# A change to a kernel

A Trainium2 kernel in raw Bass. Each change is traced through the code before it is run; then its result is given, and at the end why.

## The inputs

From the reference program:

~~~python
kernel_name = 'mk_gnn_ffn_d1_gnn_r8_d13a0a'
~~~

The reference program's inputs, by name, type and shape:

~~~text
x: float32 [6250, 256]
src: int32 [206250]
dst: int32 [206250]
edge_type_8: int32 [206250]
node_type_5: int32 [6250]
L0_gnn_basis0: float32 [4, 256, 256]
L0_gnn_comp0: float32 [8, 4]
L0_gnn_root0: float32 [256, 256]
L0_gnn_bias0: float32 [256]
L0_gnn_basis1: float32 [4, 256, 256]
L0_gnn_comp1: float32 [8, 4]
L0_gnn_root1: float32 [256, 256]
L0_gnn_bias1: float32 [256]
L0_gnn_lin_w: float32 [5, 256, 256]
L0_gnn_lin_b: float32 [5, 256]
L0_ffn_gamma: float32 [256]
L0_ffn_beta: float32 [256]
L0_ffn_Wr: float32 [256, 8]
L0_ffn_br: float32 [8]
L0_ffn_W1: float32 [8, 256, 512]
L0_ffn_b1: float32 [8, 512]
L0_ffn_W2: float32 [8, 512, 256]
L0_ffn_b2: float32 [8, 256]
~~~

## The kernel

This version passes the check below. Parts that the changes do not touch are left out, as marked.

~~~python
from contextlib import ExitStack
import math
import concourse.bass as bass
from concourse import mybir
ALU = mybir.AluOpType
ACT = mybir.ActivationFunctionType
AX = mybir.AxisListType
F32 = mybir.dt.float32
BF16 = mybir.dt.bfloat16
I32 = mybir.dt.int32
U32 = mybir.dt.uint32
P = 128
N, D, E, R, NBASIS, TYPES = 6250, 256, 206250, 8, 4, 5
EXPERTS, HID = 8, 512
EPS = 1e-5
HALVES = D // P
# ... lines 17 to 19 left out
BLOCKS = -(-N // BD)
PAIRS = -(-N // P)
# ... lines 22 to 25 left out
RUN = 3
TILES = 18
CAP = TILES * P
EROWS, ECOLS = 125, E // 125
# ... lines 30 to 32 left out
GROUP = 7
GROUPS = PAIRS // GROUP
PARTS = 3
# ... lines 36 to 50 left out
HOT_MAX = R * max(hi - lo for lo, hi in WIN)
class Chain:
    def __init__(self, eng, sem):
        self.eng, self.sem, self.base, self.n = eng, sem, 0, 0
    def begin(self, base):
        self.base, self.n = base, 0
    def link(self, ins):
        self.n += 1
        ins.then_inc(self.sem, 1)
        self.eng.wait_ge(self.sem, self.base + self.n)
def build(nc, x, src, dst, etype, ntype, basis0, comp0, root0, bias0, basis1, comp1, root1, bias1,
          lin_w, lin_b, gamma, beta, Wr, br, W1, b1, W2, b2, out):
    with ExitStack() as ctx:
        def sb(name, shape, dt):
            return ctx.enter_context(nc.sbuf_tensor(name, shape, dt))
        def sem(name):
            return ctx.enter_context(nc.semaphore(name))
# ... lines 68 to 71 left out
        table = [dram("table0", (NPAD, PARTS * D), BF16), dram("table1", (NPAD, PARTS * D), BF16)]
        idx_d = dram("idx_d", (P, BLOCKS, TILES), I32)
        rel_d = dram("rel_d", (P, BLOCKS, TILES), F32)
        inv_d = dram("inv_d", (BLOCKS, SLOTS), F32)
# ... lines 76 to 85 stand in the diff
        linw_sb = sb("linw_sb", [P, TYPES, HALVES, D], F32)
        root_sb = sb("root_sb", [P, HALVES, D], F32)
        wr_sb = sb("wr_sb", [P, HALVES, EXPERTS], F32)
# ... lines 89 to 92 left out
        comp_sb = [small[:, 40:72], sb("comp1_sb", [P, R * NBASIS], F32)[:, :]]
        linb_sb = sb("linb_sb", [TYPES, D], F32)
        b2_sb = sb("b2_sb", [EXPERTS, D], F32)
        br_sb = sb("br_sb", [1, EXPERTS], F32)
# ... lines 97 to 100 left out
        iota8 = sb("iota8", [P, EXPERTS], F32)
        pid = sb("pid", [P, 1], F32)
        hot = sb("hot", [P, 2, HOT_AT[TILES]], BF16)
        idx = sb("idx", [P, 2, TILES], I32)
        rel = sb("rel", [P, 2, TILES], F32)
        inv = sb("inv", [P, 2, SLOTS], F32)
        hcur = sb("hcur", [P, HALVES, P], F32)
        parts = sb("parts", [P, PARTS, D], BF16)
        rest = sb("rest", [P, D], F32)
        xcur = sb("xcur", [P, D], F32)
# ... lines 111 to 121 left out
        xnT = sb("xnT", [P, HALVES, P], F32)
        lg = sb("lg", [P, EXPERTS], F32)
# ... lines 124 to 126 left out
        soft = sb("soft", [P, 4], F32)
        wfull = sb("wfull", [P, 2, EXPERTS], F32)
        wfT = sb("wfT", [EXPERTS, P], F32)
        act = sb("act", [P, 2, HCH, P], F32)
        o = sb("o", [P, D], F32)
        def carve(t, at, n):
            return t[:, at:at + n]
        GW = GROUP * D
        xg = [carve(ffn_w, i * GW, GW).rearrange("p (t d) -> p t d", t=GROUP) for i in range(2)]
        xn = [carve(ffn_w, (2 + i) * GW, GW).rearrange("p (t d) -> p t d", t=GROUP) for i in range(2)]
        grest = carve(ffn_w, 4 * GW, GW).rearrange("p (t d) -> p t d", t=GROUP)
        gparts = [carve(ffn_w, 5 * GW + i * PARTS * GW // 2, PARTS * GW // 2).bitcast(BF16).rearrange(
# ... lines 139 to 143 left out
        grstd = sb("grstd", [P, 2, GROUP], F32)
        gshift = sb("gshift", [P, 2, GROUP], F32)
# ... lines 146 to 153 stand in the diff
        rel_all = hot[:, :, :].rearrange("p a c -> p (a c)").bitcast(F32)[:, 0:BLOCKS * TILES].rearrange(
            "p (b t) -> p b t", t=TILES)
# ... lines 156 to 158 left out
        limit_row = x1[:, 0:BLOCKS]
        before = x1[:, P:P + BLOCKS]
# ... lines 161 to 166 left out
        g_rows = carve(early, 3 * MW, PARTS * D // 2).bitcast(BF16)
# ... lines 168 to 177 left out
        in_window = xg[0].rearrange("p t d -> p (t d)")[:, 0:BLOCKS * TILES].rearrange("p (b t) -> p b t", t=TILES)
        general_i = sb("general_i", [1, 1], I32)
        bank = [ctx.enter_context(nc.psum_tensor(f"bank{i}", [P, 512], F32)) for i in range(8)]
        S = bank[0:2]
        T, T2, C = bank[2], bank[3], bank[4]
# ... lines 183 to 187 left out
        basis_in = [sem(f"basis_in{i}") for i in range(2)]
        ffn_in = sem("ffn_in")
        edges_f = sem("edges_f")
        edges_out = sem("edges_out")
# ... lines 192 to 202 left out
        s_general = sem("s_general")
        tables_out = sem("tables_out")
# ... lines 205 to 211 stand in the diff
        g_var = sem("g_var")
        g_std = sem("g_std")
        ln_var = sem("ln_var")
        ln_std = sem("ln_std")
        margin_done = sem("margin_done")
        tanh_done = sem("tanh_done")
        g_hi = sem("g_hi")
        g_rest = sem("g_rest")
        g_mid = sem("g_mid")
        g_lo = sem("g_lo")
        g_T = sem("g_T")
        g_Tc = sem("g_Tc")
        g_out = [sem(f"g_out{i}") for i in range(2)]
        idx_in = [sem(f"idx_in{i}") for i in range(2)]
        gathered = [sem(f"gathered{k}") for k in range(TILES)]
        used = {k: sem(f"used{k}") for k in range(RUN - 1, TILES, RUN)}
        hot_ready = sem("hot_ready")
        sc_ready = sem("sc_ready")
        tr_done = sem("tr_done")
# ... lines 231 to 275 left out
        def summed(eng, G, h, back=0):
            eng.wait_ge(used[TILES - 1], G * 2 + (START + h + 1 - back))
# ... lines 278 to 281 left out
        x_g = x[0:(GROUPS - 1) * GROUP * P, :].rearrange("(g t p) d -> g p t d", t=GROUP, p=P)
# ... lines 283 to 286 left out
        def _(sp):
            for q in (relu_done, rest_done, o_done, mid_done, lo_done, znT_done, lin_acc, *used.values()):
                sp.sem_inc(q, START)
            for i, a in enumerate((dst, etype, src)):
                sp.dma_start(raw[:, i, :], a.rearrange("(p c) -> p c", p=EROWS)).then_inc(raw_in[i], 16)
            def load_group(i, g):
                if not isinstance(g, int) or g >= 2:
                    sp.wait_ge(g_norm, g - 1)
                if isinstance(g, int) and g == GROUPS - 1:
# ... lines 296 to 299 left out
                else:
                    src_ap = x_g[g] if isinstance(g, int) else x_g[bass.ds(g, 1), :, :, :].rearrange(
                        "a p t d -> (a p) t d")
                    sp.dma_start(xg[i], src_ap).then_inc(xg_in[i], 16)
            load_group(0, 0)
# ... lines 305 to 311 stand in the diff
            sp.dma_start(root_sb[:, :, :], root0.rearrange("(k p) e -> p k e", p=P)).then_inc(weights_in, 16)
            for v, a in ((bias_sb[0], bias0), (bias_sb[1], bias1), (gamma_sb, gamma), (beta_sb, beta)):
                with nc.allow_non_contiguous_dma(reason="256 values once"):
                    sp.dma_start(v, a.rearrange("(k p) -> p k", p=P)).then_inc(weights_in, 16)
            for v, a in zip(comp_sb, (comp0, comp1)):
                sp.dma_start(v, a.rearrange("r b -> (r b)").partition_broadcast(P)).then_inc(weights_in, 16)
            with nc.allow_non_contiguous_dma(reason="4096 values once"):
                sp.dma_start(b1_sb.rearrange("p (e c) -> p e c", e=EXPERTS),
                             b1.rearrange("e (c p) -> p e c", p=P)).then_inc(weights_in, 16)
            sp.dma_start(linb_sb[:, :], lin_b).then_inc(weights_in, 16)
# ... lines 322 to 328 stand in the diff
                sp.wait_ge(g_lo, g + 1)
                dst_ap = tab_g[g] if isinstance(g, int) else tab_g[bass.ds(g, 1), :, :, :].rearrange(
                    "a p t d -> (a p) t d")
                sp.dma_start(dst_ap, gparts[i].rearrange("p t q d -> p t (q d)")).then_inc(g_out[i], 16)
            with sp.Fori(0, (GROUPS - 1) // 2 - 1) as g2:
                for i in range(2):
                    store_group(i, g2 * 2 + i)
                    load_group(i, g2 * 2 + i + 2)
            store_group(0, GROUPS - 3)
            load_group(0, GROUPS - 1)
            store_group(1, GROUPS - 2)
            store_group(0, GROUPS - 1)
# ... lines 341 to 345 left out
            def plain():
                sp.sem_inc(sp_waited, 1)
            def load_edges(h, G, p):
                summed(sp, G, h, back=2)
                plain()
# ... lines 351 to 373 left out
            def store_inv(p):
                sp.wait_ge(sc_ready, p * 2 + 2)
                sp.dma_start(inv_p[bass.ds(p, 1), :, :], inv[0:1, :, :]).then_inc(inv_out, 16)
            with sp.If(general):
                for i in range(2):
                    sp.wait_ge(g_out[i], 16 * (4 - i))
# ... lines 380 to 382 left out
            with sp.Fori(1, PAIRS) as p:
# ... lines 384 to 387 left out
            for i in range(2):
                sp.wait_ge(g_out[i], 16 * (4 - i))
            sp.wait_ge(g_Tc, GROUPS)
# ... lines 391 to 393 left out
                         W2.rearrange("e (c p) d -> p (e c) d", p=P)).then_inc(ffn_in, 16)
            sp.dma_start(linw_sb[:, :, :, :].rearrange("p t k d -> p (t k) d"),
# ... lines 396 to 402 stand in the diff
                sp.dma_start(inv[:, h, :], inv_p[bass.ds(p, 1), h, :].rearrange(
                    "a s -> (a s)").partition_broadcast(P)).then_inc(inv_in[h], 16)
# ... lines 405 to 416 left out
            with sp.Fori(1, PAIRS) as p:
# ... lines 418 to 424 left out
        def _(gp):
            def plain():
                gp.sem_inc(pool_waited, 1)
# ... lines 428 to 434 left out
            gp.iota(limit_row[:, :], [[SLOTS, BLOCKS]], base=0, channel_multiplier=0,
# ... lines 436 to 438 left out
            gp.iota(iota8[:, :], [[1, EXPERTS]], base=0, channel_multiplier=0,
# ... lines 440 to 446 left out
            gp.wait_ge(edges_out, 64)
            gp.indirect_dma_start(out=rows, out_offset=None, in_=key_d[0:E].rearrange("(p c) -> p c", c=ECOLS),
                                  in_offset=bass.IndirectOffsetOnAxis(ap=row_i[0:BLOCKS, 0:1], axis=0)).then_inc(rows_in, 16)
            gp.wait_ge(start_ready, 1)
            for i, a in enumerate((key_d, src_d)):
# ... lines 452 to 470 stand in the diff
                    n = blocks[h]
                    gp.wait_ge(idx_in[h], G * 32 + 32)
                    for k in range(TILES):
                        if k % RUN == 0:
                            gp.wait_ge(used[k + RUN - 1], n)
                            plain()
                        gp.indirect_dma_start(out=slot[:, k, :], out_offset=None, in_=table[layer],
                                              in_offset=bass.IndirectOffsetOnAxis(ap=idx[:, h, k:k + 1], axis=0)).then_inc(gathered[k], 16)
            def general_sums(layer):
# ... lines 480 to 486 left out
                with gp.Fori(0, STEPS) as i:
                    n = i + layer * STEPS
                    gp.wait_ge(edge_idx, n + 1)
                    plain()
# ... lines 491 to 493 left out
                    plain()
                    gp.wait_ge(edge_sum_out, n + 1)
                    plain()
                    gp.indirect_dma_start(out=sums_d, out_offset=bass.IndirectOffsetOnAxis(ap=g_dest, axis=0),
                                          in_=g_sum, in_offset=None, compute_op=ALU.add).then_inc(added, 16)
                    gp.wait_ge(added, n * 16 + 16)
                    plain()
            for i in range(2):
                gp.wait_ge(g_out[i], 16 * (4 - i))
# ... lines 503 to 514 left out
        def _(act_):
            sc = nc.scalar
            def norm_group(i, g):
                act_.wait_ge(g_var, g + 1)
                sc.activation(gvar[:, :], gvar[:, :], ACT.Sqrt, bias=eps_col[:, :]).then_inc(g_std, 1)
                act_.wait_ge(g_stat, g + 1)
                if not isinstance(g, int) or g >= 2:
                    act_.wait_ge(g_Tc, g - 1)
                    act_.wait_ge(g_rest, g - 1)
# ... lines 524 to 526 left out
                last.then_inc(g_norm, 1)
                act_.wait_ge(g_norm, g + 1)
                if not isinstance(g, int) or g >= 2:
                    act_.wait_ge(g_out[i], 8 * (g - i))
                sc.activation(gparts[i][:, :, 0, :], xn[i], ACT.Copy).then_inc(g_hi, 1)
                for j in range(4):
                    n = min(4, 2 * GROUP - 4 * j) // 2
                    act_.wait_ge(g_T, g * 4 + j + 1)
# ... lines 535 to 545 left out
            act_.wait_ge(weights_in, 16 * N_WEIGHTS)
            def relu(layer, G, p):
                act_.wait_ge(tr_done, G + 1)
                if layer == 0:
                    act_.wait_ge(hT_done, p)
                    act_.wait_ge(feat_saved, p)
# ... lines 552 to 555 left out
            def publish(p):
                act_.wait_ge(hT_done, p + 1)
                act_.wait_ge(parts_out, p * 16)
                sc.activation(parts[:, 0, :], T2[:, 0:D], ACT.Copy).then_inc(hi_done, 1)
                act_.wait_ge(rest_done, START + p + 1)
                sc.activation(parts[:, 1, :], rest[:, :], ACT.Copy).then_inc(mid_done, 1)
                act_.wait_ge(lo_done, START + p + 1)
                act_.wait_ge(mid_done, START + p + 1)
                act_.dma_start(tab_p[bass.ds(p, 1), :, :].rearrange("a p d -> (a p) d"),
# ... lines 565 to 567 left out
            with act_.Fori(1, PAIRS) as p:
                relu(0, p, p)
                publish(p)
            def dense(p, n=P):
                act_.wait_ge(out_done, p * 16)
                relu(1, p + PAIRS, p)
                for i in range(2):
                    act_.wait_ge(ln_var, p * 2 + i + 1)
                    sc.activation(std[:, :], mv[:, 1:2], ACT.Sqrt, bias=eps_col[:, :]).then_inc(ln_std, 1)
                act_.wait_ge(znT_done, START + p + 1)
                for k in range(HALVES):
# ... lines 579 to 586 stand in the diff
                        act_.wait_ge(y_ps, p * EXPERTS + e - 1)
                    for c in range(HCH):
# ... lines 589 to 594 stand in the diff
                act_.wait_ge(o_done, START + p + 1)
                act_.dma_start(out[bass.ds(p * P, n), :], o[0:n, :]).then_inc(out_done, 16)
            dense(0)
            with act_.Fori(1, PAIRS - 1) as p:
                dense(p)
            dense(PAIRS - 1, LAST)
            act_.wait_ge(out_done, 16 * PAIRS)
        @block.vector
        def _(dve):
            v = nc.vector
            ch = Chain(dve, s_dve)
            chg = Chain(dve, s_general)
            def plain():
                v.memset(idle[:, :], 0.0)
# ... lines 609 to 619 stand in the diff
            ch.link(v.tensor_scalar(found[B, 0:1], T[B, 0:1], -1.0, 0.0, ALU.add, ALU.max))
            v.tensor_copy(row_i[B, :], found[B, 0:1]).then_inc(row_ready, 1)
            dve.wait_ge(rows_in, 16)
            ch.link(v.tensor_scalar(rows, rows, limit_col[B, 0:1], None, ALU.is_lt))
            ch.link(v.tensor_reduce(found[B, 1:2], rows, AX.X, ALU.add))
# ... lines 625 to 633 stand in the diff
                ch.link(last)
                plain()
                for t in range(GROUP):
                    last = v.bn_aggr(gmv[:, t, :], gstats[:, t, :])
                ch.link(last)
                v.tensor_copy(gvar[:, :], gmv[:, :, 1]).then_inc(g_var, 1)
                dve.wait_ge(g_std, g + 1)
# ... lines 641 to 664 stand in the diff
            for j in range(TILES // 2):
                dve.wait_ge(win_T, j + 1)
                for a in range(2):
# ... lines 668 to 670 left out
                    v.tensor_scalar(rel_all[:, :, k], pb, float(-R * WIN[k][0]), None, ALU.add)
                    last = v.tensor_copy(idx_all[:, :, k], pi)
                last.then_inc(win_copied, 1)
            dve.wait_ge(win_copied, TILES // 2)
            ch.begin(ch.base + ch.n)
            ch.link(v.tensor_scalar(in_window, rel_all, 0.0, None, ALU.is_ge))
            for k in range(TILES):
                last = v.scalar_tensor_tensor(out=in_window[:, :, k], in0=rel_all[:, :, k],
                                              scalar=float(HOT_AT[k + 1] - HOT_AT[k]), in1=in_window[:, :, k],
                                              op0=ALU.is_lt, op1=ALU.mult)
            ch.link(last)
            v.tensor_reduce(found[:, 3:4], in_window, AX.XY, ALU.add).then_inc(matched, 1)
            dve.wait_ge(matched_sum, 1)
            v.tensor_scalar(general_i[:, :], C[0:1, 0:1], float(E), None, ALU.is_lt).then_inc(general_known, 1)
            v.memset(idle[:, :], 0.0).then_inc(tables_ready, 1)
            general = is_general(dve)
            def general_sums(layer):
                dve.wait_ge(below_made, layer + 1)
                with dve.Fori(0, STEPS) as i:
# ... lines 690 to 694 left out
                    chg.link(v.tensor_scalar(same, T[:, 0:P], g_key, None, ALU.is_equal))
                    chg.link(v.tensor_tensor(before_me, same, below, ALU.mult))
                    v.tensor_reduce(g_tmp[:, 0:1], before_me, AX.X, ALU.add).then_inc(same_ready, 1)
                    dve.wait_ge(same_ready, n + 1)
                    v.tensor_scalar(g_tmp[:, 1:2], g_tmp[:, 0:1], 0.5, None, ALU.is_lt)
                    chg.link(v.tensor_tensor(g_tmp[:, 2:3], g_key, spare_row, ALU.subtract))
                    v.scalar_tensor_tensor(out=g_dest, in0=g_tmp[:, 2:3], scalar=g_tmp[:, 1:2], in1=spare_row,
                                           op0=ALU.mult, op1=ALU.add).then_inc(dest_ready, 1)
# ... lines 703 to 719 stand in the diff
                with dve.Else():
                    one_hots_fast(h, G)
            def one_hots_fast(h, G):
                dve.wait_ge(idx_in[h], G * 32 + 32)
                summed(dve, G, h, back=2)
                for k in range(TILES):
# ... lines 726 to 729 left out
            def scale(layer, h, G, p):
                summed(dve, G, h)
                iv = inv[:, h, :]
                if layer == 0:
                    dve.wait_ge(inv_out, p * 16)
                    ch.link(v.tensor_scalar(iv, C[:, :], 1.0, None, ALU.max))
# ... lines 736 to 742 stand in the diff
                        S[k][:, :].rearrange("p (n r) -> p n r", r=R),
                        iv.rearrange("p (n r) -> p n r", r=R), ALU.mult)
                last.then_inc(sc_ready, 1)
            def save(p):
# ... lines 747 to 751 left out
                v.tensor_tensor(rest[:, :], T2[:, 0:D], parts[:, 0, :], ALU.subtract).then_inc(rest_done, 1)
                dve.wait_ge(mid_done, START + p + 1)
                v.tensor_tensor(parts[:, 2, :], rest[:, :], parts[:, 1, :], ALU.subtract).then_inc(lo_done, 1)
            def layer_norm(dst_, src_, count):
                plain()
                ch.link(v.bn_stats(stats[:, :], src_))
                plain()
                v.bn_aggr(mv[:, :], stats[:, :]).then_inc(ln_var, 1)
# ... lines 760 to 771 stand in the diff
                    acc = xcur if j == 0 else x1
                    s = tmask[:, j:j + 1] if j < TYPES else 1.0
                    v.scalar_tensor_tensor(out=x1[:, :], in0=YP[j % 2][:, 0:D], scalar=s, in1=acc[:, :],
                                           op0=ALU.mult, op1=ALU.add).then_inc(lin_acc, 1)
                    dve.wait_ge(lin_acc, START + p * 6 + j + 1)
                dve.wait_ge(znT_done, START + p)
                ch.link(layer_norm(zn[:, :], x1[:, :], p * 2 + 1))
                layer_norm(zn[:, :], zn[:, :], p * 2 + 2).then_inc(zn_done, 1)
            def route(p):
                dve.wait_ge(lg_done, p + 1)
                v.tensor_copy(lg[:, :], T[:, 0:EXPERTS]).then_inc(lg_read, 1)
                dve.wait_ge(lg_read, p + 1)
                plain()
                ch.link(v.max(top[:, :], lg[:, :]))
                plain()
                ch.link(v.max_index(topi[:, :], top[:, :], lg[:, :]))
                v.tensor_copy(topf[:, :], topi[:, 0:2])
                v.tensor_tensor(soft[:, 0:1], top[:, 0:1], top[:, 1:2], ALU.subtract).then_inc(margin_done, 1)
                dve.wait_ge(tanh_done, p + 1)
                v.tensor_scalar(soft[:, 2:3], soft[:, 1:2], 0.5, 0.5, ALU.mult, ALU.add)
                ch.link(v.tensor_scalar(soft[:, 3:4], soft[:, 1:2], -0.5, 0.5, ALU.mult, ALU.add))
                v.tensor_scalar(wfull[:, 0, :], iota8[:, :], topf[:, 0:1], soft[:, 2:3], ALU.is_equal, ALU.mult)
                ch.link(v.tensor_scalar(wfull[:, 1, :], iota8[:, :], topf[:, 1:2], soft[:, 3:4],
# ... lines 795 to 809 stand in the diff
                one_hots(1, g0)
                scale(layer, 0, g0, 0)
# ... lines 812 to 836 stand in the diff
                    assert ch.n == per, ch.n
                ch.begin(base + per * (PAIRS - 2))
                body(PAIRS - 1, more=False)
# ... lines 840 to 845 stand in the diff
            dve.wait_ge(weights_in, 16 * N_WEIGHTS)
# ... lines 847 to 857 stand in the diff
            t = nc.tensor
            pe.wait_ge(s_const, 3)
            pe.wait_ge(s_before, 1)
            t.matmul(T[0:BLOCKS, 0:1], before[0:EROWS, :], ones_f[0:EROWS, 0:1], start=True,
                     stop=True).then_inc(s_count, 1)
            def turn_group(i, g):
                pe.wait_ge(g_norm, g + 1)
                pe.wait_ge(g_Tc, g)
                for j in range(4):
                    n = min(4, 2 * GROUP - 4 * j) // 2
                    for k in range(HALVES):
# ... lines 869 to 875 left out
            with pe.Fori(1, (GROUPS - 1) // 2) as g2:
                for i in range(2):
                    turn_group(i, g2 * 2 + i)
            turn_group(0, GROUPS - 1)
            pe.wait_ge(win_rel, 1)
            for j in range(TILES // 2):
# ... lines 882 to 890 left out
            pe.wait_ge(win_copied, TILES // 2)
# ... lines 892 to 894 left out
            def general_sums(layer):
                with pe.Fori(0, STEPS) as i:
                    n = i + layer * STEPS
                    pe.wait_ge(edge_in, n * 32 + 32)
                    t.matmul(T[:, 0:P], g_key.broadcast_to([P, P]), ident[:, :], start=True,
# ... lines 900 to 902 left out
                    t.matmul(T2[:, D:MCOLS], same, ones_b[:, 0:1], start=True, stop=True)
                    for q in range(PARTS):
# ... lines 905 to 911 stand in the diff
                    for q in range(QUADS):
                        at = slice(q * P, (q + 1) * P)
                        if layer == 0:
                            t.matmul(C[:, at], sums_sb[h][:, q, D:MCOLS].broadcast_to([P, P]), ident[:, :],
                                     start=True, stop=True)
# ... lines 917 to 930 stand in the diff
                                 skip_group_check=True)
                    for f in range(HALVES):
                        for q in range(PARTS):
                            last = t.matmul(S[f][:, R * lo:R * hi],
                                            slot[:, k, q * D + f * P:q * D + (f + 1) * P], oh,
                                            start=(k == 0 and q == 0), stop=(k == TILES - 1 and q == PARTS - 1),
                                            skip_group_check=True)
# ... lines 938 to 944 stand in the diff
                    pe.wait_ge(o_done, START + p)
                for o_ in range(HALVES):
                    n = 0
# ... lines 948 to 957 stand in the diff
                pe.wait_ge(rest_done, START + p)
                for k in range(HALVES):
                    last = t.transpose(T2[:, k * P:(k + 1) * P], hcur[:, k, :], ident[:, :])
                last.then_inc(hT_done, 1)
            def typed(p):
                pe.wait_ge(relu_done, START + p + (PAIRS + 1))
                pe.wait_ge(mask_done, p + 1)
                for j in range(TYPES + 1):
                    if j >= 2:
                        pe.wait_ge(lin_acc, START + p * 6 + (j - 1))
                    Y = YP[j % 2][:, 0:D]
                    if j < TYPES:
                        t.matmul(Y, hcur[:, 0, :], linw_sb[:, j, 0, :], start=True, stop=False)
                        last = t.matmul(Y, hcur[:, 1, :], linw_sb[:, j, 1, :], start=False, stop=True)
# ... lines 972 to 982 stand in the diff
                t.matmul(T[:, 0:EXPERTS], ones_f[0:1, :], br_sb[:, :], start=False, stop=True).then_inc(lg_done, 1)
                def up(e):
                    if e >= 2:
                        pe.wait_ge(h_act, p * EXPERTS + (e - 1))
                    for c in range(HCH):
                        for k in range(HALVES):
                            last = t.matmul(HP[e % 2][:, c * P:(c + 1) * P], w1_sb[:, e, k, c * P:(c + 1) * P],
                                            xnT[:, k, :], start=(k == 0), stop=(k == HALVES - 1))
                    last.then_inc(h_ps, 1)
                def down(e):
                    pe.wait_ge(h_act, p * EXPERTS + (e + 1))
                    if e >= 2:
                        pe.wait_ge(y_acc, p * EXPERTS + (e - 1))
                    else:
                        pe.wait_ge(lin_acc, START + p * 6 + 6)
                    for c in range(HCH):
                        last = t.matmul(YP[e % 2][:, 0:D], act[:, e % 2, c, :], w2_sb[:, e, c, :],
                                        start=(c == 0), stop=(c == HCH - 1))
                    last.then_inc(y_ps, 1)
                up(0)
                up(1)
                for e in range(EXPERTS):
                    down(e)
                    if e + 2 < EXPERTS:
                        up(e + 2)
                    if e == 1:
                        pe.wait_ge(wf_done, p + 1)
                        t.transpose(T2[0:EXPERTS, 256:256 + P], wfull[:, 0, :], ident[:, :]).then_inc(wfT_ps, 1)
                    if e == 5:
                        pe.wait_ge(wfT_done, p + 1)
                        t.matmul(T[:, 0:D], wfT[:, :], b2_sb[:, :], start=True, stop=True).then_inc(b2_ps, 1)
            pe.wait_ge(g_Tc, GROUPS)
            pe.wait_ge(weights_in, 16 * N_WEIGHTS)
            with pe.If(general):
# ... lines 1017 to 1023 stand in the diff
                aggregate(0, 1, p)
                turn(p - 1)
            transform(0, PAIRS - 1, PAIRS - 1)
            turn(PAIRS - 1)
            with pe.If(general):
# ... lines 1029 to 1046 stand in the diff
        'L0_gnn_lin_b', 'L0_ffn_gamma', 'L0_ffn_beta', 'L0_ffn_Wr', 'L0_ffn_br', 'L0_ffn_W1', 'L0_ffn_b1',
        'L0_ffn_W2', 'L0_ffn_b2']
def kernel(**inputs):
# ... lines 1050 to 1059 left out
    args.append(nc.dram_tensor("out_0_dram", (N, D), _mybir.dt.float32, kind="ExternalOutput").ap())
# ... lines 1061 to 1063 left out
~~~

## The check

Each version is built for the chip and then run in the instruction-level simulator with its race detector on. The run must end, and the outputs must be finite and agree with the reference within bounds. A version can fail by a data race, a semaphore race, a deadlock, NaN or inf, wrong values, a read of memory that it has not written, or a refusal by the build. The simulator fills memory that was never written with NaN and refuses most reads of bytes that still belong to an earlier tile.

## Change 1, to the kernel above

~~~diff
--- before.py
+++ after.py
@@ -76,10 +76,9 @@
         sums_d = dram("sums_d", (MROWS, MCOLS), F32)
         featT = sb("featT", [P, HALVES, NPAD], F32)
         slot = sb("slot", [P, TILES, PARTS * D], BF16)
-        wrel = sb("wrel", [P, R, HALVES, D], F32)
+        basis_sb = sb("basis_sb", [P, NBASIS, HALVES, D], F32)
+        mixed = sb("mixed", [P, NBASIS, HALVES, P], F32)
         scaled = sb("scaled", [P, HALVES, R, P], F32)
-        basis = scaled[:, :, :, :].rearrange("p a r n -> p (a r n)").rearrange(
-            "p (b k e) -> p b k e", b=NBASIS, k=HALVES)
         ffn_w = sb("ffn_w", [P, HALVES * EXPERTS * HID + EXPERTS * HCH * D], F32)
         w1_sb = ffn_w[:, 0:HALVES * EXPERTS * HID].rearrange("p (e k h) -> p e k h", e=EXPERTS, k=HALVES)
         w2_sb = ffn_w[:, HALVES * EXPERTS * HID:].rearrange("p (e c d) -> p e c d", e=EXPERTS, c=HCH)
@@ -146,8 +145,9 @@
         early = slot[:, :, :].rearrange("p t d -> p (t d)").bitcast(F32)
         raw = early[0:EROWS, 0:3 * ECOLS].bitcast(I32).rearrange("p (a c) -> p a c", a=3)
         win = early[0:BLOCKS, 0:2 * CAP].rearrange("p (a c) -> p a c", a=2)
-        late = wrel[:, :, :, :].rearrange("p r k d -> p (r k d)")
-        edge_f = late[0:EROWS, 0:2 * ECOLS].rearrange("p (a c) -> p a c", a=2)
+        late = scaled[:, :, :, :].rearrange("p a r n -> p (a r n)")
+        edge_f = [late[0:EROWS, 0:ECOLS],
+                  basis_sb[:, :, :, :].rearrange("p b k d -> p (b k d)")[0:EROWS, 0:ECOLS]]
         rows = linw_sb[:, :, :, :].rearrange("p t k d -> p (t k d)")[0:BLOCKS, 0:ECOLS]
         idx_all = carve(ffn_w, 5 * GW + PARTS * GW, BLOCKS * TILES).bitcast(I32).rearrange(
             "p (b t) -> p b t", t=TILES)
@@ -205,7 +205,7 @@
         pool_waited = sem("pool_waited")
         sp_waited = sem("sp_waited")
         s_dve = sem("s_dve")
-        s_wrel = sem("s_wrel")
+        mixed_ready = sem("mixed_ready")
         xg_in = [sem(f"xg_in{i}") for i in range(2)]
         g_stat = sem("g_stat")
         g_norm = sem("g_norm")
@@ -305,7 +305,7 @@
             load_group(1, 1)
             sp.wait_ge(edges_f, 2)
             for i, a in enumerate((key_d, src_d)):
-                sp.dma_start(a[0:E].rearrange("(p c) -> p c", p=EROWS), edge_f[:, i, :]).then_inc(edges_out, 16)
+                sp.dma_start(a[0:E].rearrange("(p c) -> p c", p=EROWS), edge_f[i]).then_inc(edges_out, 16)
             sp.wait_ge(s_const, 1)
             for i, a in enumerate((key_d, src_d)):
                 sp.dma_start(a[E:EWINDOWS * CAP].rearrange("(p c) -> p c", p=PADROWS), padt[i]).then_inc(edges_out, 16)
@@ -322,7 +322,9 @@
             sp.dma_start(b2_sb[:, :], b2).then_inc(weights_in, 16)
             sp.dma_start(br_sb[:, :], br.rearrange("(a e) -> a e", a=1)).then_inc(weights_in, 16)
             sp.dma_start(wr_sb[:, :, :], Wr.rearrange("(k p) e -> p k e", p=P)).then_inc(weights_in, 16)
-            sp.dma_start(basis, basis0.rearrange("b (k p) e -> p b k e", p=P)).then_inc(basis_in[0], 16)
+            sp.wait_ge(edges_out, 64)
+            sp.dma_start(basis_sb[:, :, :, :].rearrange("p b k e -> p (b k) e"),
+                         basis0.rearrange("b (k p) e -> p (b k) e", p=P)).then_inc(basis_in[0], 16)
             def store_group(i, g):
                 sp.wait_ge(g_hi, g + 1)
                 sp.wait_ge(g_mid, g + 1)
@@ -396,7 +398,8 @@
                          lin_w.rearrange("t (k p) d -> p (t k) d", p=P)).then_inc(ffn_in, 16)
             sp.wait_ge(tr_done, PAIRS)
             sp.dma_start(root_sb[:, :, :], root1.rearrange("(k p) e -> p k e", p=P)).then_inc(basis_in[1], 16)
-            sp.dma_start(basis, basis1.rearrange("b (k p) e -> p b k e", p=P)).then_inc(basis_in[1], 16)
+            sp.dma_start(basis_sb[:, :, :, :].rearrange("p b k e -> p (b k) e"),
+                         basis1.rearrange("b (k p) e -> p (b k) e", p=P)).then_inc(basis_in[1], 16)
             sp.wait_ge(inv_out, 16 * PAIRS)
             def load_inv(h, G, p):
                 sp.wait_ge(sc_ready, (G * 2 + h) - 1)
@@ -452,19 +455,6 @@
                 gp.indirect_dma_start(out=win[:, i, :], out_offset=None,
                                       in_=a.rearrange("(p c) -> p c", c=CAP),
                                       in_offset=bass.IndirectOffsetOnAxis(ap=start_i[0:BLOCKS, 0:1], axis=1)).then_inc(win_in, 16)
-            def mid(i, g):
-                gp.wait_ge(g_rest, g + 1)
-                gp.wait_ge(g_out[i], 16 * ((g - i) // 2) if isinstance(g, int) else 8 * (g - i))
-                gp.tensor_copy(gparts[i][:, :, 1, :], grest).then_inc(g_mid, 1)
-            mid(0, 0)
-            mid(1, 1)
-            with gp.Fori(1, (GROUPS - 1) // 2) as g2:
-                for i in range(2):
-                    gp.wait_ge(g_rest, g2 * 2 + i + 1)
-                    gp.wait_ge(g_out[i], g2 * 16)
-                    plain()
-                    gp.tensor_copy(gparts[i][:, :, 1, :], grest).then_inc(g_mid, 1)
-            mid(0, GROUPS - 1)
             def gathers(layer, G):
                 blocks = [gp.snap(G * 2 + (START + h)) for h in range(2)]
                 for h in range(2):
@@ -579,8 +569,6 @@
                     last = sc.activation(xnT[:, k, :], T2[:, k * P:(k + 1) * P], ACT.Identity,
                                          bias=beta_sb[:, k:k + 1], scale=gamma_sb[:, k:k + 1])
                 last.then_inc(xnT_done, 1)
-                act_.wait_ge(margin_done, p + 1)
-                sc.activation(soft[:, 1:2], soft[:, 0:1], ACT.Tanh, scale=0.5).then_inc(tanh_done, 1)
                 for e in range(EXPERTS):
                     act_.wait_ge(h_ps, p * EXPERTS + e + 1)
                     if e >= 2:
@@ -589,6 +577,9 @@
                         last = sc.activation(act[:, e % 2, c, :], HP[e % 2][:, c * P:(c + 1) * P], ACT.Gelu,
                                              bias=b1_sb[:, e * HCH + c:e * HCH + c + 1])
                     last.then_inc(h_act, 1)
+                    if e == 0:
+                        act_.wait_ge(margin_done, p + 1)
+                        sc.activation(soft[:, 1:2], soft[:, 0:1], ACT.Tanh, scale=0.5).then_inc(tanh_done, 1)
                     if e == 4:
                         act_.wait_ge(wfT_ps, p + 1)
                         sc.activation(wfT[:, :], T2[0:EXPERTS, 256:256 + P], ACT.Copy).then_inc(wfT_done, 1)
@@ -609,11 +600,11 @@
             dve.wait_ge(s_const, 3)
             for i in range(3):
                 dve.wait_ge(raw_in[i], 16)
-            v.scalar_tensor_tensor(out=edge_f[:, 0, :], in0=raw[:, 0, :], scalar=float(R), in1=raw[:, 1, :],
+            v.scalar_tensor_tensor(out=edge_f[0], in0=raw[:, 0, :], scalar=float(R), in1=raw[:, 1, :],
                                    op0=ALU.mult, op1=ALU.add).then_inc(edges_f, 1)
-            v.tensor_copy(edge_f[:, 1, :], raw[:, 2, :]).then_inc(edges_f, 1)
+            v.tensor_copy(edge_f[1], raw[:, 2, :]).then_inc(edges_f, 1)
             dve.wait_ge(edges_f, 2)
-            v.tensor_scalar(before[0:EROWS, :], limit_row[0:EROWS, :], edge_f[:, 0, 0:1], None,
+            v.tensor_scalar(before[0:EROWS, :], limit_row[0:EROWS, :], edge_f[0][:, 0:1], None,
                             ALU.is_gt).then_inc(s_before, 1)
             dve.wait_ge(s_count, 1)
             B = slice(0, BLOCKS)
@@ -625,9 +616,10 @@
             ch.link(v.scalar_tensor_tensor(out=found[B, 2:3], in0=found[B, 0:1], scalar=float(ECOLS),
                                            in1=found[B, 1:2], op0=ALU.mult, op1=ALU.add))
             v.tensor_copy(start_i[B, :], found[B, 2:3]).then_inc(start_ready, 1)
-            def group(i, g):
+            def group_stats(i, g):
                 dve.wait_ge(xg_in[i], 8 * (g - i) + 16 + (16 if isinstance(g, int) and g == GROUPS - 1 else 0))
-                dve.wait_ge(g_norm, g)
+                if not isinstance(g, int) or g >= 1:
+                    dve.wait_ge(g_norm, g)
                 plain()
                 for t in range(GROUP):
                     last = v.bn_stats(gstats[:, t, :], xg[i][:, t, :])
@@ -641,24 +633,30 @@
                 ch.link(v.reciprocal(grstd[:, i, :], gvar[:, :]))
                 v.scalar_tensor_tensor(out=gshift[:, i, :], in0=gmv[:, :, 0], scalar=-1.0,
                                        in1=grstd[:, i, :], op0=ALU.mult, op1=ALU.mult).then_inc(g_stat, 1)
+            def group_parts(i, g):
                 dve.wait_ge(g_hi, g + 1)
-                dve.wait_ge(g_mid, g)
-                dve.wait_ge(g_lo, g)
+                if not isinstance(g, int) or g >= 1:
+                    dve.wait_ge(g_lo, g)
                 v.tensor_tensor(grest, xn[i], gparts[i][:, :, 0, :], ALU.subtract).then_inc(g_rest, 1)
+                dve.wait_ge(g_rest, g + 1)
+                v.tensor_copy(gparts[i][:, :, 1, :], grest).then_inc(g_mid, 1)
                 dve.wait_ge(g_mid, g + 1)
                 v.tensor_tensor(gparts[i][:, :, 2, :], grest, gparts[i][:, :, 1, :],
                                 ALU.subtract).then_inc(g_lo, 1)
             GL = 3
-            ch0 = ch.n
-            group(0, 0)
-            group(1, 1)
-            assert ch.n == ch0 + 2 * GL
+            group_stats(0, 0)
+            group_stats(1, 1)
+            group_parts(0, 0)
+            ch0 = ch.n - 2 * GL
             with dve.Fori(1, (GROUPS - 1) // 2) as g2:
                 for i in range(2):
                     ch.begin(g2 * (2 * GL) + (ch0 + i * GL))
-                    group(i, g2 * 2 + i)
+                    group_stats(i, g2 * 2 + i)
+                    group_parts(1 - i, g2 * 2 + i - 1)
             ch.begin(ch0 + GL * (GROUPS - 1))
-            group(0, GROUPS - 1)
+            group_stats(0, GROUPS - 1)
+            group_parts(1, GROUPS - 2)
+            group_parts(0, GROUPS - 1)
             dve.wait_ge(win_in, 32)
             v.tensor_scalar(win[:, 0, :], win[:, 0, :], limit_col[B, 0:1], None,
                             ALU.subtract).then_inc(win_rel, 1)
@@ -703,17 +701,19 @@
                     dve.wait_ge(edge_sum, n + 1)
                     v.tensor_copy(g_sum, T2[:, 0:MCOLS]).then_inc(edge_sum_out, 1)
                     assert chg.n == 3
-            def relations(layer):
-                dve.wait_ge(basis_in[layer], 16 * (layer + 1))
-                for b in range(NBASIS):
-                    for r in range(R):
-                        s = comp_sb[layer][:, r * NBASIS + b:r * NBASIS + b + 1]
-                        if b == 0:
-                            last = v.tensor_scalar(wrel[:, r, :, :], basis[:, b, :, :], s, None, ALU.mult)
-                        else:
-                            last = v.scalar_tensor_tensor(out=wrel[:, r, :, :], in0=basis[:, b, :, :], scalar=s,
-                                                          in1=wrel[:, r, :, :], op0=ALU.mult, op1=ALU.add)
-                    ch.link(last) if b < NBASIS - 1 else last.then_inc(s_wrel, 1)
+            def mix_bases(layer, first, last_):
+                for j in range(first, last_):
+                    r, b = divmod(j, NBASIS)
+                    s = comp_sb[layer][:, r * NBASIS + b:r * NBASIS + b + 1]
+                    if r == 0:
+                        ins = v.tensor_scalar(mixed[:, b, :, :], scaled[:, :, r, :], s, None, ALU.mult)
+                    else:
+                        ins = v.scalar_tensor_tensor(out=mixed[:, b, :, :], in0=scaled[:, :, r, :], scalar=s,
+                                                     in1=mixed[:, b, :, :], op0=ALU.mult, op1=ALU.add)
+                    if b == NBASIS - 1 and r < R - 1:
+                        ch.link(ins)
+                if last_ == R * NBASIS:
+                    ins.then_inc(mixed_ready, 1)
             def one_hots(h, G):
                 with dve.If(general):
                     pass
@@ -736,7 +736,8 @@
                     ch.link(v.reciprocal(iv, iv))
                 else:
                     dve.wait_ge(inv_in[h], p * 16 + 16)
-                dve.wait_ge(tr_done, G)
+                if h == 0:
+                    dve.wait_ge(mixed_ready, G)
                 for k in range(HALVES):
                     last = v.tensor_tensor(
                         scaled[:, k, :, h * BD:(h + 1) * BD].rearrange("p r n -> p n r"),
@@ -760,12 +761,13 @@
                 dve.wait_ge(ln_std, count)
                 ch.link(v.reciprocal(rstd[:, :], std[:, :]))
                 return v.tensor_scalar(dst_, src_, mv[:, 0:1], rstd[:, 0:1], ALU.subtract, ALU.mult)
-            def typed(p):
+            def masks(p):
                 dve.wait_ge(node_in, p * 48 + 48)
                 v.tensor_scalar(tmask[:, :], iota8[:, 0:TYPES], ntcol[:, 0:1], None, ALU.is_equal)
                 v.tensor_scalar(tmaskT[:, :], ntrow[:, :], pid[0:TYPES, 0:1], None,
                                 ALU.is_equal).then_inc(mask_done, 1)
                 dve.wait_ge(mask_done, p + 1)
+            def typed(p):
                 dve.wait_ge(o_done, START + p)
                 for j in range(TYPES + 1):
                     dve.wait_ge(lin_ps, p * 6 + j + 1)
@@ -795,15 +797,17 @@
                                         ALU.is_equal, ALU.mult))
                 v.tensor_tensor(wfull[:, 0, :], wfull[:, 0, :], wfull[:, 1, :], ALU.add).then_inc(wf_done, 1)
                 dve.wait_ge(wf_done, p + 1)
-            def mix(p):
+            def mix(p, between=lambda e: None):
                 for e in range(EXPERTS):
                     dve.wait_ge(y_ps, p * EXPERTS + e + 1)
                     acc = x1 if e == 0 else o
                     v.scalar_tensor_tensor(out=o[:, :], in0=YP[e % 2][:, 0:D], scalar=wfull[:, 0, e:e + 1],
                                            in1=acc[:, :], op0=ALU.mult, op1=ALU.add).then_inc(y_acc, 1)
                     dve.wait_ge(y_acc, p * EXPERTS + e + 1)
+                    between(e)
                 dve.wait_ge(b2_ps, p + 1)
                 v.tensor_tensor(o[:, :], o[:, :], T[:, 0:D], ALU.add).then_inc(o_done, 1)
+            MIXES = R * NBASIS
             def layer_steps(layer):
                 g0 = layer * PAIRS
                 one_hots(0, g0)
@@ -812,25 +816,36 @@
                 one_hots(0, g0 + 1)
                 scale(layer, 1, g0, 0)
                 one_hots(1, g0 + 1)
+                if layer == 1:
+                    dve.wait_ge(tr_done, g0)
+                mix_bases(layer, 0, MIXES)
                 base = ch.base + ch.n
                 def body(p, more=True):
                     G = p + g0
+                    if layer == 1:
+                        masks(p - 1)
                     scale(layer, 0, G, p)
-                    if more:
-                        one_hots(0, G + 1)
                     if layer == 0:
+                        if more:
+                            one_hots(0, G + 1)
                         scale(layer, 1, G, p)
                         if more:
                             one_hots(1, G + 1)
                         save(p - 1)
-                    else:
-                        typed(p - 1)
-                        scale(layer, 1, G, p)
-                        if more:
-                            one_hots(1, G + 1)
-                        route(p - 1)
-                        mix(p - 1)
-                per = 4 if layer == 0 else 5 + 4
+                        dve.wait_ge(tr_done, G)
+                        mix_bases(layer, 0, MIXES)
+                        return
+                    typed(p - 1)
+                    scale(layer, 1, G, p)
+                    route(p - 1)
+                    dve.wait_ge(tr_done, G)
+                    def between(e):
+                        mix_bases(layer, e * MIXES // EXPERTS, (e + 1) * MIXES // EXPERTS)
+                        if more and e in (1, 4):
+                            plain()
+                            one_hots(e // 4, G + 1)
+                    mix(p - 1, between)
+                per = 4 + R - 1 if layer == 0 else 5 + 4 + R - 1
                 with dve.Fori(1, PAIRS - 1) as p:
                     ch.begin(p * per + (base - per))
                     body(p)
@@ -840,6 +855,7 @@
                 if layer == 0:
                     save(PAIRS - 1)
                 else:
+                    masks(PAIRS - 1)
                     typed(PAIRS - 1)
                     route(PAIRS - 1)
                     mix(PAIRS - 1)
@@ -847,11 +863,9 @@
             dve.wait_ge(tables_out, 32)
             with dve.If(general):
                 general_sums(0)
-            relations(0)
             layer_steps(0)
             with dve.If(general):
                 general_sums(1)
-            relations(1)
             layer_steps(1)
         @block.tensor
         def _(pe):
@@ -905,7 +919,7 @@
                         last = t.matmul(T2[:, 0:D], same, g_rows[:, q * D:(q + 1) * D], start=(q == 0),
                                         stop=(q == PARTS - 1))
                     last.then_inc(edge_sum, 1)
-            def aggregate(layer, h, G):
+            def aggregate(layer, h, G, late=lambda: None):
                 pe.wait_ge(sc_ready, G * 2 + h)
                 with pe.If(general):
                     pe.wait_ge(sums_in[h], G * 16 + 16)
@@ -917,14 +931,17 @@
                         for f in range(HALVES):
                             last = t.transpose(S[f][:, at], sums_sb[h][:, q, f * P:(f + 1) * P], ident[:, :])
                     last.then_inc(used[TILES - 1], 1)
+                    late()
                 with pe.Else():
-                    aggregate_fast(layer, h, G)
-            def aggregate_fast(layer, h, G):
+                    aggregate_fast(layer, h, G, late)
+            def aggregate_fast(layer, h, G, late):
                 pe.wait_ge(hot_ready, G * 2 + h + 1)
                 full = pe.snap(G * 32 + (h * 16 + 16)) if not isinstance(G, int) else G * 32 + h * 16 + 16
                 for k in range(TILES):
                     lo, hi = WIN[k]
                     oh = hot[:, h, HOT_AT[k]:HOT_AT[k + 1]]
+                    if k == TILES - RUN:
+                        late()
                     pe.wait_ge(gathered[k], full)
                     if layer == 0:
                         t.matmul(C[:, R * lo:R * hi], ones_b[:, :], oh, start=(k == 0), stop=(k == TILES - 1),
@@ -938,7 +955,7 @@
                     if k % RUN == RUN - 1:
                         last.then_inc(used[k], 1)
             def transform(layer, G, p):
-                pe.wait_ge(sc_ready, G * 2 + 2)
+                pe.wait_ge(mixed_ready, G + 1)
                 if layer == 0:
                     pe.wait_ge(relu_done, START + p)
                 else:
@@ -948,10 +965,10 @@
                     for k in range(HALVES):
                         t.matmul(T[:, o_ * P:(o_ + 1) * P], root_sb[:, k, o_ * P:(o_ + 1) * P],
                                  featT[:, k, bass.ds(p * P, P)], start=(k == 0), stop=False)
-                        for r in range(R):
+                        for b in range(NBASIS):
                             n += 1
-                            last = t.matmul(T[:, o_ * P:(o_ + 1) * P], wrel[:, r, k, o_ * P:(o_ + 1) * P],
-                                            scaled[:, k, r, :], start=False, stop=(n == R * HALVES))
+                            last = t.matmul(T[:, o_ * P:(o_ + 1) * P], basis_sb[:, b, k, o_ * P:(o_ + 1) * P],
+                                            mixed[:, b, k, :], start=False, stop=(n == NBASIS * HALVES))
                 last.then_inc(tr_done, 1)
             def turn(p):
                 pe.wait_ge(relu_done, START + p + 1)
@@ -972,11 +989,12 @@
                     else:
                         last = t.matmul(Y, tmaskT[:, :], linb_sb[:, :], start=True, stop=True)
                     last.then_inc(lin_ps, 1)
-            def experts(p):
+            def turn_normed(p):
                 pe.wait_ge(zn_done, p + 1)
                 for k in range(HALVES):
                     last = t.transpose(T2[:, k * P:(k + 1) * P], zn[:, k * P:(k + 1) * P], ident[:, :])
                 last.then_inc(znT_done, 1)
+            def experts(p):
                 pe.wait_ge(xnT_done, p + 1)
                 for k in range(HALVES):
                     t.matmul(T[:, 0:EXPERTS], xnT[:, k, :], wr_sb[:, k, :], start=(k == 0), stop=False)
@@ -1017,7 +1035,7 @@
                 general_sums(0)
             aggregate(0, 0, 0)
             aggregate(0, 1, 0)
-            pe.wait_ge(s_wrel, 1)
+            pe.wait_ge(basis_in[0], 16)
             with pe.Fori(1, PAIRS) as p:
                 aggregate(0, 0, p)
                 transform(0, p - 1, p - 1)
@@ -1029,18 +1047,18 @@
                 general_sums(1)
             aggregate(1, 0, PAIRS)
             aggregate(1, 1, PAIRS)
-            pe.wait_ge(s_wrel, 2)
             pe.wait_ge(basis_in[1], 32)
             pe.wait_ge(ffn_in, 48)
             pe.wait_ge(feat_saved, PAIRS)
             with pe.Fori(1, PAIRS) as p:
+                transform(1, p + (PAIRS - 1), p - 1)
                 aggregate(1, 0, p + PAIRS)
-                transform(1, p + (PAIRS - 1), p - 1)
                 typed(p - 1)
-                aggregate(1, 1, p + PAIRS)
+                aggregate(1, 1, p + PAIRS, lambda: turn_normed(p - 1))
                 experts(p - 1)
             transform(1, 2 * PAIRS - 1, PAIRS - 1)
             typed(PAIRS - 1)
+            turn_normed(PAIRS - 1)
             experts(PAIRS - 1)
 _INS = ['x', 'src', 'dst', 'edge_type_8', 'node_type_5', 'L0_gnn_basis0', 'L0_gnn_comp0', 'L0_gnn_root0',
         'L0_gnn_bias0', 'L0_gnn_basis1', 'L0_gnn_comp1', 'L0_gnn_root1', 'L0_gnn_bias1', 'L0_gnn_lin_w',
~~~

### Trace

1. The hunks in order.
   - Buffers: `wrel` goes; `basis_sb` and `mixed` arrive; `basis` no longer aliases `scaled`.
   - `late` is now `scaled`; `edge_f` is a list over `scaled` and `basis_sb`.
   - `s_wrel` becomes `mixed_ready`.
   - SP stores `edge_f[i]`, waits `edges_out` 64, then loads `basis_sb`; basis1 gets the same target.
   - Pool loses `mid`; DVE makes that copy, and `group` splits into `group_stats` and `group_parts`.
   - ACT's Tanh moves behind expert 0.
   - `mix_bases` replaces `relations`; `scale` waits `mixed_ready`; `masks` is split from `typed`; `mix` gets `between`; `per` changes.
   - PE: `late` callback, `transform` over bases, `turn_normed`, layer-1 loop reordered.

2. Space and views. Per partition, `wrel` held 8*2*256*4 = 16384 bytes. `basis_sb` takes 8192 and `mixed` 4096, so the total shrinks by 4096. Each `edge_f` part needs ECOLS = 206250/125 = 1650 words; both `scaled` and `basis_sb` have 2048. Other uses of `late` would be in omitted lines.

3. Is `edge_f` overwritten while its stores read it? `edges_out` receives four increments of 16: two from `edge_f`, two from `padt`. SP waits for 64 before loading `basis_sb`. DVE first writes `scaled` much later, after `dve.wait_ge(rows_in, 16)`; Pool issued that gather after its own `edges_out` 64. Both halves are ordered.

4. Removing `mid` removed Pool's `g_out[i]` waits. Can DVE write part 1 of `gparts[i]` while the store of g-2 reads it? DVE waits `g_hi` g+1, and ACT waited `g_out[i]` at 8*(g-i) before that increment for g >= 2. At g=4, i=0 this is 32, both earlier stores. `grest` for g waits `g_lo` g, after the preceding copy and subtraction. The copy waits `g_rest` g+1 and the subtraction waits `g_mid` g+1. The removed waits are replaced by transitive ones.

5. Group order: PAIRS=49, GROUPS=7. DVE runs stats 0, stats 1, parts 0; in the loop stats 2, parts 1, stats 3, parts 2, stats 4, parts 3, stats 5, parts 4; then stats 6, parts 5, parts 6. Could this deadlock? ACT's group g needs `g_rest` g-1, from parts g-2, which precedes stats g. SP store g needs parts g, which needs load g+1, issued after store g-1. At the end, store 4, load 6, store 5 also fits. The chain is three links per stats; `ch0` subtracts six, so g=2 begins at `ch0+6` and g=6 at `ch0+18`. No cycle appears.

6. Algebra: sum over r of scaled_r times sum over b of comp[r,b] basis_b equals sum over b of basis_b applied to sum over r of comp[r,b] scaled_r. `s` uses r*4+b as before. In `transform`, n reaches 8 = NBASIS*HALVES on the last matmul, so stop is correct. The root matmul still starts each output half.

7. Chain count in `mix_bases`: links for r=0..6, seven, and r=7 increments `mixed_ready`. Layer 0 has two links per `scale`, so 4+7=11. Layer 1 has five for the norms and four in `route`, plus seven, 16. Split by e, j is 4e..4e+3, exactly one r per expert; each link precedes the next r. Both match `per`.

8. Buffer reuse. The mix for G raises `mixed_ready` to G+1; `scale` at h=0 waits G, so the previous mix has finished reading `scaled`. The mix at G waits `tr_done` G, so transform G-1 has finished reading `mixed`. Layer 1's first mix waits 49, and layer 0 makes 49 transforms. PE waits `mixed_ready` G+1. Values at the boundary, 49 then 50, agree.

9. Does DVE read `scaled` before its own writes finish? The vector page of the Trainium skill says the pipeline drain does not secure a same-engine read-after-write; a semaphore or one intervening DVE op removes the measured staleness. In layer 1's body, the links of `route` follow `scale(layer, 1, G, p)`. In layer 0's body, `save` waits `mid_done`, which ACT gives after DVE's later `rest_done`. Besides layer 1's wait for `tr_done`, the first mix of each layer has only `one_hots(1, g0 + 1)` between. Its printed waits, `idx_in` and `summed` back=2, do not name the second `scale`. The one-hot instructions that signal `hot_ready` do intervene in the fast path, and the queue is FIFO. Whether SP's order makes `idx_in` follow `sc_ready` lies in omitted lines. On the chip the intervening operations close it; explicit ordering for the detector stays a residual doubt.

10. Layer 1 trip p=1: PE does transform 49 (needs `mixed_ready` 50), aggregate h=0 at 50, typed 0, aggregate h=1 with `turn_normed(0)` at k=15, experts 0. DVE does masks 0, scale h=0, typed 0 giving `zn_done` 1, and only then waits for aggregate h=1. The callback is thus already fed. `route` needs `lg_done`, after PE's experts begin; `tr_done` 50 precedes experts in PE order. The one-hots at e=1 and e=4 serve the next trip. On the last trip, transform 97 needs `mixed_ready` 98, made in body 48. This runs without a cycle in the printed lines; SP's node-load order is omitted.

11. PSUM. `turn_normed` writes `T2` while `S` accumulates, in another bank. Layer 1's earlier ACT reads of `T2` ended at `xnT_done` and `wfT_done`, both waited on by PE. Moving `transform` ahead reuses `T`, after `o_done` covers the bias read. `late()` appears in both branches, so `znT_done` rises once either way.

12. Tanh after expert 0: ACT waits `margin_done`, which DVE gives from `lg_done`; PE raised that before `up`. PE's wait for `wf_done` comes after `down(1)`, which needs ACT expert 1, after Tanh. `between` does not hold `route`. No circular wait.

13. Forecast. Counts, algebra, reuse and order agree. The riskiest new access is DVE's first read of `scaled` in the opening `mix_bases`; the line closing it is the intervening `one_hots(1, g0 + 1)` on the same in-order queue. A data race there is the main alternative. A pass is expected.

Verdict before the run: it passes the check (chance of passing: 62 in 100).

### Result

The version failed with a data race.

~~~text
RaceCondition: Single-core race (core 0)
READ(scaled) without proper synchronization with prior op WRITE(scaled) which is DVE instruction #283, but this READ is only synchronized with DVE instructions through #282.
Prior Instruction I-1856 : DVE TensorTensor wait:S[s_dve]>=31 out=[dt.float32@scaled_set+64:[[2048, 128], [1, 64], [128, 8]]] in=[dt.float32@bank0_set:[[512, 128], [1, 512]], dt.float32@inv_set+512:[[1024, 128], [1, 512]]] op=AluOpType.mult 
Current Instruction I-1882 : DVE TensorScalarPtr out=[dt.float32@mixed_set:[[1024, 128], [1, 256]]] in=[dt.float32@scaled_set:[[2048, 128], [1024, 2], [1, 128]], dt.float32@small_set+40:[[96, 128], [1, 1]]] op0=AluOpType.mult reverse0=False op1=AluOpType.bypass reverse1=False apply_transpose=False is_tensor_scalar_addr=False is_scalar_tensor_tensor=False is_tensor_tensor_scan=False negate_second_output=False 
~~~

## Trying a fix

Step 9's residual doubt is the fault: write #283, `scaled_set+64` from bank0, is k=0 of `scale(layer, 1, g0, 0)`; I-1882 is the opening `mix_bases` read, ordered only through #282. The intervening one-hots supply no wait. A DVE wait for `sc_ready` at `g0 * 2 + 2` must precede that read.

~~~diff
--- before.py
+++ after.py
@@ -819,4 +819,5 @@
                 if layer == 1:
                     dve.wait_ge(tr_done, g0)
+                dve.wait_ge(sc_ready, g0 * 2 + 2)
                 mix_bases(layer, 0, MIXES)
                 base = ch.base + ch.n
~~~

Each `scale` raises `sc_ready` once on its last write, so counts 2 and 100 cover both halves before the first mix of each layer. The increment is earlier in DVE order, so no deadlock arises, and chain counts stay put. Later bodies are ordered by `mid_done` or by the links of `route`. A second fault in layer 1's reordered loop, hidden so far, is the remaining risk. Chance of passing: 80 in 100.

The patched version passed the check.

The pass confirms that the missing completion wait was the whole failure under this check; the patched version was not run on a chip. The message reports layer 0's opening: `small_set+40` is `comp_sb[0]`. The patch orders that opening and layer 1's as well, where no race was shown and SP's order lies in omitted lines, and it keeps all of the change. It gives up only DVE's freedom to start that mix before its second `scale` completes. "The intervening one-hots supply no wait" is false: `one_hots_fast` waits on `idx_in[h]` and in `summed`, but neither covers that write.

## Why change 1 failed

`scale` gives its completion only as `last.then_inc(sc_ready, 1)`, which DVE did not await before the opening mix. The wait in `one_hots(1, g0 + 1)` comes too early: in layer 0 `summed` asks for 1*2 + START + 1 + 1 - 2 = START + 2, which `aggregate(0, 0, 0)` and `aggregate(0, 1, 0)` supply, and the second of them waits for `sc_ready` 1, the h=0 scale alone.

Before the change PE read `scaled`, in `transform`, behind `pe.wait_ge(sc_ready, G * 2 + 2)`. The change dropped that wait and moved the reader to DVE.

The rule is the message's, and the Trainium skill's vector page also refuses to trust DVE order for a read after a write. It adds that one intervening DVE operation removed the staleness it measured. The fast path has one-hots between, while the general branch is `pass`, so harm on a chip is unclear.

The trace in hindsight. Step 9 reached the right pair and the right place. It said "On the chip the intervening operations close it" and kept ordering for the detector as "a residual doubt". Step 13 then closed it wrongly: it made those one-hots "the line closing it", as if a measurement of staleness on silicon also satisfied a checker that demands a completion wait. An in-order queue is not a wait.

Step 9 rightly said that the printed waits "do not name the second `scale`", but did not work out which aggregation the `summed` wait reaches. The lost wait in `transform` was visible in the diff, yet step 8 checked only the reuse of `scaled` and `mixed`, not when `scaled` is complete.

Step 9 placed the one-hots in "the fast path", but its chip claim and step 13 dropped that limit, though `one_hots` runs `pass` under `general`. Step 3's "DVE first writes `scaled` much later" overlooks that `edge_f[0]` itself lies in `scaled`; its ordering conclusion stands. Step 10 puts transform 97 on the last trip; PE issues it after the loop, whose last trip does transform 96, and the count of 98 stands.

To carry over. When a change moves a reader from one engine onto the engine that writes the buffer, find the semaphore wait or explicit drain that covers the last write on every path, prologue included; other intervening instructions on that queue do not count for this checker.
